# Cross-attention block with layer norms and a top-two mixture of experts

A Trainium2 kernel in raw Bass, and a series of changes to it. Each change is traced through the code, then its result is given.

The kernel handles 2048 tokens as 16 tiles of 128, in four groups of four tiles. The tensor engine (PE) does projections, scores, transposes and expert products into eight PSUM banks. The scalar engine copies PSUM out and evaluates exponentials and Silu, the vector engine does maxima, normalisation and routing, and gpsimd builds block operands and powers. Each of these four engines runs its own `step` on the same skewed schedule, with steps 0 to 3 and 12 to 15 unrolled and 4 to 11 in a loop of two bodies of four steps, before the expert slots begin. Named semaphores, counted per tile, group, half or expert unit, order every hand-over between engines, and most per-tile buffers come in pairs chosen by the tile's parity.

## The inputs

The reference program's inputs, by name, type and shape:

~~~text
x: float32 [32, 64, 128]
ctx_1024: float32 [32, 64, 128]
mask_Bx1x1xS2_bk0: bool [32, 1, 1, 64]
L0_xattn_Wq: float32 [128, 128]
L0_xattn_Wk: float32 [128, 128]
L0_xattn_Wv: float32 [128, 128]
L0_xattn_Wo: float32 [128, 128]
L0_ffn_router_w: float32 [16, 128]
L0_ffn_router_bias: float32 [16]
L0_ffn_up_proj: float32 [16, 128, 64]
L0_ffn_gate_proj: float32 [16, 128, 64]
L0_ffn_down_proj: float32 [16, 64, 128]
L0_ffn_sh_gate: float32 [128, 128]
L0_ffn_sh_up: float32 [128, 128]
L0_ffn_sh_down: float32 [128, 128]
~~~

## The kernel

This version passes the check below. Parts that the changes do not touch are left out, as marked.

~~~python
from contextlib import ExitStack
import numpy as np
import concourse.bass as bass
from concourse import mybir
F32 = mybir.dt.float32
F32R = mybir.dt.float32r
BF16 = mybir.dt.bfloat16
U8 = mybir.dt.uint8
U32 = mybir.dt.uint32
ALU = mybir.AluOpType
ACT = mybir.ActivationFunctionType
AX_X = mybir.AxisListType.X
P = 128
BATCHES, S, D = 32, 64, 128
HEADS, DK = 16, 8
TOKENS = BATCHES * S
TILES = TOKENS // P
BPT = P // S
HG = HEADS // 2
ROWS = HG * DK
PAIRS = HEADS // 2
DV = DK + 1
PW = 32
EXPERTS, E_DIM = 16, 64
EPAIRS = EXPERTS // 2
UNITS = EPAIRS + 1
GT = 4
GROUPS = TILES // GT
GN = GT * P
LN_EPS = 1e-5
W_MOE = 3 * UNITS * P
W_UNIT = 3 * P
W_STEP = W_MOE // TILES
W_FIRST = 4 * W_STEP
CB_BUFS = 4
SCORE_SCALE = float(DK) ** 0.5
def build_program(nc, x, x_t, ctx_t, mask_row, mask_half, mask_col, w_att, router_bias, w_moe, consts, out):
    stack = ExitStack()
    with stack:
        def sb(name, shape, dt=F32):
            return stack.enter_context(nc.sbuf_tensor(name, shape, dt))
        def sem(name):
            return stack.enter_context(nc.semaphore(name))
# ... lines 44 to 63 left out
        comb_dram = nc.dram_tensor("comb_rows", (2, EXPERTS, TOKENS // 2), F32, kind="Internal").ap()
# ... lines 65 to 87 left out
        exp_scale = sb("exp_scale", [P, TILES])
        neg_half = sb("neg_half", [P, GT])
        eps_sb = sb("eps_sb", [P, GT])
        pause = sb("pause", [P, 8])
        q_blk = [sb(f"q_blk{p}", [P, 2, BPT, S]) for p in range(2)]
        k_blk = [sb(f"k_blk{p}", [P, 2, HG, S]) for p in range(2)]
        v_blk = [sb(f"v_blk{p}", [P, BPT, PAIRS, PW]) for p in range(2)]
        pvt_sb = sb("pvt_sb", [P, 2 * P])
        smax = [sb(f"smax{p}", [P, HEADS]) for p in range(2)]
        prob = [sb(f"prob{p}", [P, HEADS * S]) for p in range(2)]
        prob_t = [sb(f"prob_t{p}", [P, PAIRS, P]) for p in range(2)]
        inv_den = [sb(f"inv_den{p}", [P, HEADS]) for p in range(2)]
        att = [sb(f"att{p}", [P, HEADS, DK]) for p in range(2)]
        att_t = [sb(f"att_t{p}", [P, P]) for p in range(2)]
# ... lines 102 to 124 left out
        banks = [stack.enter_context(nc.psum_tensor(f"bank{i}", [P, GN], F32)) for i in range(8)]
# ... lines 126 to 167 left out
        s_score = [sem(f"s_score{g}") for g in range(2)]
        s_max = [sem(f"s_max{g}") for g in range(2)]
        s_sub = [sem(f"s_sub{g}") for g in range(2)]
        s_exp = [sem(f"s_exp{g}") for g in range(2)]
        s_pt = [sem(f"s_pt{h}") for h in range(2)]
        s_pt_sb = [sem(f"s_pt_sb{h}") for h in range(2)]
        s_pvt = sem("s_pvt")
        s_pvt_sb = sem("s_pvt_sb")
        s_pv = sem("s_pv")
        s_vwide = sem("s_vwide")
        s_iden = sem("s_iden")
        s_att = sem("s_att")
        s_at = sem("s_at")
        s_at_sb = sem("s_at_sb")
        s_wo = sem("s_wo")
        s_x1 = sem("s_x1")
# ... lines 184 to 197 left out
        s_top_v = sem("s_top_v")
        s_top_i = sem("s_top_i")
        s_top_f = sem("s_top_f")
        s_route = [sem(f"s_route{h}") for h in range(2)]
        s_tanh = sem("s_tanh")
        s_w_top = sem("s_w_top")
        s_marked = sem("s_marked")
        s_ct = sem("s_ct")
        s_ct_sb = sem("s_ct_sb")
        s_gate = sem("s_gate")
        s_up = sem("s_up")
        s_comb_out = [sem(f"s_comb_out{h}") for h in range(2)]
        s_cb = [sem(f"s_cb{k}") for k in range(CB_BUFS)]
# ... lines 211 to 222 left out
        wqc_ps = banks[0][:, 0:D]
        v_ps, q_ps = banks[2:4]
        k_ps = [banks[1], banks[4]]
        count_ps = banks[7]
        score_ps = banks[5:7]
        pt_ps = [banks[7], banks[0]]
        pvt_ps = banks[1][:, 0:2 * P]
        pv_ps = banks[1][:, 2 * P:]
        at_ps, wo_ps, tail_ps = (bank[:, 0:P] for bank in banks[2:5])
        gate_ps = [banks[5], banks[7]]
        up_ps = [banks[6], banks[0]]
        ct_ps = banks[2][:, 2 * P:3 * P]
        moe_ps = banks[3]
        yt_ps = banks[4]
        yt_half = [banks[4], banks[1]]
        LEAD, TRAIL = -1, 3
        STEPS = 4
        def peel(step, t):
            step(t, t % 2, lambda lag: 0 <= t - lag < TILES)
        def pipeline(eng, step):
            start = TRAIL + 1
            bodies = (TILES - 2 - start) // STEPS
            end = start + bodies * STEPS
            for t in range(LEAD + 1, start):
                peel(step, t)
            with eng.Fori(0, bodies) as i:
                for k in range(STEPS):
                    step(i * STEPS + (start + k), (start + k) % 2, lambda lag: True)
            for t in range(end, TILES):
                peel(step, t)
        def expert_slots(eng, slot, first):
            for m in range(first, UNITS):
                slot(0, m)
            with eng.Fori(0, GROUPS - 1) as i:
                for m in range(UNITS):
                    slot(i + 1, m)
            for m in range(2):
                slot(GROUPS, m)
        def exists(g, m, back=0):
            n = g * UNITS + m - back if isinstance(g, int) else 0
            return 0 <= n < GROUPS * UNITS
        def back_to_buffer(m):
            return {0: 1, 1: 3}.get(m, 2)
        def last_half(h):
            first = (GROUPS - 1) * GT + h * GT // 2
            return slice(first, first + GT // 2)
        def hid_pieces(g, m):
            last_unit = isinstance(g, int) and (g, m) == (GROUPS, 0)
            return [slice(h * GN // 2, (h + 1) * GN // 2) for h in range(2)] if last_unit else [slice(0, GN)]
        def wait_hid(eng, g, m):
            if m == 0:
                eng.wait_ge(s_hid_u, g * UNITS + 1)
            elif m > 0:
                eng.wait_ge(s_hid, g * EPAIRS + m)
            else:
                eng.wait_ge(s_hid, g * EPAIRS + (m + 1))
        def combined(eng, ops, half, written):
            tiles = slice(half * TILES // 2, (half + 1) * TILES // 2)
            eng.wait_ge(s_w_top, half + 1)
            eng.wait_ge(s_marked, half + 1)
            for k, dst in ((0, comb[half]), (1, comb_b[half])):
                last = ops.tensor_tensor(dst[:, :, :], dst[:, :, :],
                                         w_top[:, tiles, k].rearrange("p (o t) -> p o t", o=1)
                                         .broadcast_to([P, EXPERTS, TILES // 2]), ALU.mult)
            last.then_inc(written, 1)
            eng.wait_ge(written, 1)
            ops.tensor_tensor(comb[half][:, :, :], comb[half][:, :, :], comb_b[half][:, :, :], ALU.add).then_inc(written, 1)
        def w_slice(w, u, kind):
            c = (3 * u + kind) * P
            return w[:, c:c + P]
        block = stack.enter_context(nc.Block())
        @block.sync
        def _(sp):
            sp.dma_start(consts_sb[:, :], consts).then_inc(s_const, 16)
            sp.dma_start(w_att_sb[:, :], w_att).then_inc(s_wproj, 16)
            for g in range(GROUPS):
                cols = slice(g * GN, (g + 1) * GN)
                sp.dma_start(ctxt_sb[:, cols], ctx_t[:, cols]).then_inc(s_ctxt[g], 16)
                if g > 0:
                    tiles = slice((g - 1) * GT, g * GT)
                    sp.dma_start(x_sb[:, tiles, :], x_view[:, tiles, :]).then_inc(s_x[g - 1], 16)
            sp.dma_start(x_sb[:, 3 * GT:, :], x_view[:, 3 * GT:, :]).then_inc(s_x[3], 16)
            sp.dma_start(w_moe_sb[:, 0:W_FIRST], w_moe[:, 0:W_FIRST]).then_inc(s_wmoe[0], 16)
            sp.dma_start(w_moe_sb[:, W_FIRST:], w_moe[:, W_FIRST:]).then_inc(s_wmoe[1], 16)
            def result_out(n):
                sp.wait_ge(s_y, n + 1)
                tiles = slice(n * GT, (n + 1) * GT) if n < GROUPS - 1 else last_half(n - (GROUPS - 1))
                sp.dma_start(out_view[:, tiles, :], x_sb[:, tiles, :]).then_inc(s_out, 16)
            def weights_out(half):
                sp.wait_ge(s_ct_sb, half + 1)
                sp.dma_start(comb_dram[half].rearrange("e (t n) -> (e t) n", n=P), comb_row[half][:, :])\
                    .then_inc(s_comb_out[half], 16)
                sp.wait_ge(s_comb_out[half], 16)
            def weights_of_pair(g, pair):
                n = g * EPAIRS + pair
                if n >= CB_BUFS:
                    sp.wait_ge(s_hid, n - CB_BUFS + 1)
                cols = slice(g % 2 * GN, (g % 2 + 1) * GN)
                for e in range(2):
                    sp.dma_start(cb[n % CB_BUFS][e * E_DIM:(e + 1) * E_DIM, :],
                                 comb_dram[g // 2, 2 * pair + e:2 * pair + e + 1, cols].broadcast_to([E_DIM, GN]))\
                        .then_inc(s_cb[n % CB_BUFS], 16)
# ... lines 325 to 334 left out
        @block.gpsimd
        def _(pool):
            nc.gpsimd.memset(half_sb[:, :], 0.5).then_inc(s_half, 1)
            nc.gpsimd.memset(neg_half[:, :], -0.5).then_inc(s_half, 1)
            nc.gpsimd.memset(eps_sb[:, :], LN_EPS).then_inc(s_half, 1)
            nc.gpsimd.memset(neg_mean_sb[:, :], -1.0 / D).then_inc(s_half, 1)
            for p in range(2):
                nc.gpsimd.memset(v_blk[p][:, :, :, :].rearrange("p b j w -> p (b j w)"), 0.0).then_inc(s_vwide, 1)
            nc.gpsimd.memset(v_all[:, TILES // 2:, :, :, :, :].rearrange("p t b j e d -> p (t b j e d)"), 0.0)\
                .then_inc(s_zero[1], 1)
            pool.wait_ge(s_half, 4)
            def rstd1_of(g):
                p = g % 2
                tiles = slice(g * GT, (g + 1) * GT)
                pool.wait_ge(s_veps1, g + 1)
                nc.gpsimd.tensor_tensor(rstd1[p][:, :], veps1[p][:, :], neg_half[:, :], ALU.pow).then_inc(s_rstd1, 1)
                pool.wait_ge(s_rstd1, g + 1)
                pool.wait_ge(s_any, 2)
                nc.gpsimd.tensor_tensor(exp_scale[:, tiles], rstd1[p][:, :], any_scale[:, tiles],
                                        ALU.mult).then_inc(s_escale, 1)
            def mask_ctx(g):
                cols = slice(g * GN, (g + 1) * GN)
                pool.wait_ge(s_ctxt[g], 16)
                pool.wait_ge(s_share_row, g + 1)
                nc.gpsimd.tensor_tensor(ctxt_sb[:, cols], ctxt_sb[:, cols], share_row[:, cols],
                                        ALU.mult).then_inc(s_ctxv, 1)
            def q_block(t, p, first):
                if not first:
                    pool.wait_ge(s_score[1], t - 1)
                nc.gpsimd.tensor_tensor(
                    q_blk[p][:, :, :, :],
                    q_all[:, bass.ds(t, 1), :, :].rearrange("p o g (c s) -> p (o g) c s", c=1).broadcast_to([P, 2, BPT, S]),
                    half_mask_sb.rearrange("p (o b e) -> p o b e", o=1, e=1).broadcast_to([P, 2, BPT, S]), ALU.mult)
            def k_blocks(t, p):
                for g in range(2):
                    last = nc.gpsimd.tensor_tensor(
                        k_blk[p][:, g, :, :],
                        k_all[:, bass.ds(t, 1), g, :].broadcast_to([P, HG, S]),
                        hmask_sb.rearrange("p (h o) -> p h o", o=1).broadcast_to([P, HG, S]), ALU.mult)
                last.then_inc(s_blk, 1)
# ... lines 375 to 385 left out
            LOW_WEIGHTS = ((0, 1, 2), (3, 4), (5, 6), (7, 8))
            def low_weights(u):
                cols = slice(u * W_UNIT, (u + 1) * W_UNIT)
                pool.wait_ge(s_w_hi, min(TILES, -(-(u + 1) * W_UNIT // W_STEP)))
                nc.gpsimd.tensor_tensor(w_lo[:, cols], w_moe_sb[:, cols], w_hi[:, cols].bitcast(F32),
                                        ALU.subtract).then_inc(s_w_lo, 1)
            def step(t, p, on):
                if isinstance(t, int) and t <= TRAIL:
                    pool.wait_ge(s_q_sb, (t + 2) // GT + 1)
                    pool.wait_ge(s_k_sb, (t + 2) // GT + 1)
                if on(-2):
                    q_block(t + 2, p, first=False)
                if on(2):
                    pool.wait_ge(s_mv2, t - 1)
                    nc.gpsimd.tensor_tensor(veps2[p][:, :], mv2[p][:, 1:2], eps_sb[:, 0:1], ALU.add).then_inc(s_veps2, 1)
                    pool.wait_ge(s_veps2, t - 1)
                    nc.gpsimd.tensor_tensor(rstd2[p][:, :], veps2[p][:, :], neg_half[:, 0:1],
                                            ALU.pow).then_inc(s_rstd2, 1)
                    pool.wait_ge(s_rstd2, t - 1)
                    pool.wait_ge(s_nmean2, t - 1)
                    nc.gpsimd.tensor_tensor(bias2[p][:, :], neg_mean2[p][:, :], rstd2[p][:, :], ALU.mult).then_inc(s_bias2, 1)
                if on(-2):
                    k_blocks(t + 2, p)
                    if isinstance(t, int) and t < GROUPS - 1:
                        rstd1_of(t + 1)
                    if isinstance(t, int) and t == TRAIL:
                        pool.wait_ge(s_q_sb, GROUPS)
                        pool.wait_ge(s_k_sb, GROUPS)
                elif t - (TILES - 2) < len(LOW_WEIGHTS):
                    for u in LOW_WEIGHTS[t - (TILES - 2)]:
                        low_weights(u)
                if on(2):
                    cols = bass.ds((t - 2) * P, P)
                    pool.wait_ge(s_xt2_hi, t - 1)
                    nc.gpsimd.tensor_tensor(xt2_lo[:, cols], xt2[p][:, :], xt2_hi[:, cols].bitcast(F32),
                                            ALU.subtract).then_inc(s_xt2_lo, 1)
# ... lines 422 to 426 left out
        def _(act):
            act.dma_start(mcol8[:, :], mask_col).then_inc(s_mask_col, 16)
            act.dma_start(mrow8[:, 0:GN], mask_row[:, 0:GN].broadcast_to([P, GN])).then_inc(s_mask_row[0], 16)
            act.dma_start(xt_sb[:, 0:GN], x_t[:, 0:GN]).then_inc(s_xtin[0], 16)
            act.wait_ge(s_half, 1)
            nc.scalar.copy(pause[:, 0:1], half_sb[:, 0:1])
            act.dma_start(mrow8[:, GN:], mask_row[:, GN:].broadcast_to([P, TOKENS - GN])).then_inc(s_mask_row[1], 16)
            for g in range(1, GROUPS):
                cols = slice(g * GN, (g + 1) * GN)
# ... lines 436 to 453 left out
            def queries_out(g):
                act.wait_ge(s_q, g + 1)
                nc.scalar.copy(q_all[:, g * GT:(g + 1) * GT, :, :].rearrange("p t g s -> p g t s"),
                               q_ps[:, :].rearrange("p (g t s) -> p g t s", g=2, t=GT)).then_inc(s_q_sb, 1)
            def keys_out(g):
                act.wait_ge(s_k, g + 1)
                nc.scalar.copy(k_all[:, g * GT:(g + 1) * GT, :, :].rearrange("p t g s -> p g t s"),
                               k_ps[g % 2][:, :].rearrange("p (g t s) -> p g t s", g=2, t=GT)).then_inc(s_k_raw, 1)
            def values_out(g):
                act.wait_ge(s_v, g + 1)
                for b in range(BPT):
                    for e in range(2):
                        last = nc.scalar.copy(
                            v_all[e * S:(e + 1) * S, g * GT:(g + 1) * GT, b, :, e, 0:DK],
                            v_ps[b * S:(b + 1) * S, :].rearrange("p (t j e d) -> p t j e d", t=GT, e=2, d=DK)[:, :, :, e, :])
                last.then_inc(s_v_sb, 1)
            def step(t, p, on):
                q = 1 - p
                if isinstance(t, int) and t == TILES - 4:
                    tanh_of(0)
                if isinstance(t, int) and t == TILES - 1:
                    weights_to_sbuf(0)
                if isinstance(t, int) and t == 0:
                    act.wait_ge(s_wmoe[0], 16)
                if isinstance(t, int) and t == TRAIL:
                    act.wait_ge(s_wmoe[1], 16)
                if on(-1):
                    if isinstance(t, int) and t < 0:
                        act.wait_ge(s_vwide, 2)
                        act.wait_ge(s_vden, 2)
                        act.wait_ge(s_v_sb, 1)
                    elif isinstance(t, int) and t == 0:
                        act.wait_ge(s_v_sb, GROUPS)
                    nc.scalar.copy(v_blk[q][:, :, :, 0:2 * DV].rearrange("p b j w -> p (b j) w"),
                                   v_all[:, bass.ds(t + 1, 1), :, :, :, :].rearrange("p o b j e d -> p (o b j) (e d)"))\
                        .then_inc(s_vblk, 1)
                if on(0):
                    cols = bass.ds(t * W_STEP, W_STEP)
                    nc.scalar.copy(w_hi[:, cols], w_moe_sb[:, cols]).then_inc(s_w_hi, 1)
                def transposed(h):
                    act.wait_ge(s_pt[h], t + 1)
                    nc.scalar.copy(prob_t[p][:, h * GT:(h + 1) * GT, :],
                                   pt_ps[h][:, :].rearrange("p (j q) -> p j q", q=P)).then_inc(s_pt_sb[h], 1)
                def exponentials(g):
                    act.wait_ge(s_escale, min((t + 1) // GT + 1, GROUPS) if isinstance(t, int) else GROUPS)
                    act.wait_ge(s_sub[g], t + 2)
                    nc.scalar.activation(prob[q][:, g * GN:(g + 1) * GN], prob[q][:, g * GN:(g + 1) * GN], ACT.Exp,
                                         scale=exp_scale[:, bass.ds(t + 1, 1)]).then_inc(s_exp[g], 1)
                if on(0):
                    transposed(0)
                if on(2):
                    act.wait_ge(s_bias2, t - 1)
                    nc.scalar.activation(xn2[p][:, :], x_sb[:, bass.ds(t - 2, 1), :].rearrange("p o d -> p (o d)"),
                                         ACT.Identity, scale=rstd2[p][:, :], bias=bias2[p][:, :]).then_inc(s_xn2, 1)
                if on(1):
                    act.wait_ge(s_at, t)
                    nc.scalar.copy(att_t[q][:, :], at_ps[:, 0:P]).then_inc(s_at_sb, 1)
                if on(0):
                    transposed(1)
                if on(2):
                    act.wait_ge(s_xt2, t - 1)
                    cols = bass.ds((t - 2) * P, P)
                    nc.scalar.copy(xt2[p][:, :], tail_ps[:, 0:P])
                    nc.scalar.copy(xt2_hi[:, cols], tail_ps[:, 0:P]).then_inc(s_xt2_hi, 1)
                if on(-1):
                    exponentials(0)
                if on(0):
                    act.wait_ge(s_pvt, t + 1)
                    nc.scalar.copy(pvt_sb[:, :], pvt_ps).then_inc(s_pvt_sb, 1)
                if on(-1):
                    exponentials(1)
            def weights_to_sbuf(half):
                act.wait_ge(s_ct, half + 1)
                nc.scalar.copy(comb_row[half][:, :], ct_ps).then_inc(s_ct_sb, 1)
            def tanh_of(half):
                tiles = slice(half * TILES // 2, (half + 1) * TILES // 2)
                act.wait_ge(s_top_f, (half + 1) * TILES // 2)
                nc.scalar.activation(half_tanh[:, tiles], gap[:, tiles], ACT.Tanh, scale=0.5).then_inc(s_tanh, 1)
                act.wait_ge(s_tanh, half + 1)
                for k, sign in ((0, -0.5), (1, 0.5)):
                    last = nc.scalar.activation(w_top[:, tiles, k], half_tanh[:, tiles], ACT.Identity, scale=sign,
                                                bias=half_sb[:, 0:1])
                last.then_inc(s_w_top, 1)
            for g in range(GROUPS):
                queries_out(g)
                if g == GROUPS - 2:
                    peel(step, LEAD)
                keys_out(g)
                if g == 0:
                    shares()
                values_out(g)
            def silu(g, m):
                n, r = g * UNITS + m, m % 2
                act.wait_ge(s_gate, n + 1)
                if exists(g, m, back=2):
                    act.wait_ge(s_hid_u, n - back_to_buffer(m) + 1)
                nc.scalar.activation(sig[r][:, :], gate_ps[r][:, :], ACT.Silu).then_inc(s_sig, 1)
            def high_part(g, m):
                n, k = g * UNITS + m, (m - 1) % 3
                wait_hid(act, g, m - 1)
                if exists(g, m, back=4):
                    act.wait_ge(s_down, n - 3)
                for cols in hid_pieces(g, m):
                    nc.scalar.copy(hid_hi[k][:, cols], hid[k][:, cols]).then_inc(s_hid_hi, 1)
            def slot(g, m):
                if m == 2 and exists(g, m, back=UNITS):
                    act.wait_ge(s_down, g * UNITS)
                    nc.scalar.copy(moe_t[:, :], moe_ps[:, :]).then_inc(s_moe_sb, 1)
                if exists(g, m):
                    silu(g, m)
# ... lines 564 to 583 left out
        def _(dve):
            def norm1(g, p):
                dve.wait_ge(s_x[g], 16)
                for i in range(GT):
                    nc.vector.bn_stats(stats1[p][:, i, :], x_sb[:, g * GT + i, :]).then_inc(s_stat1, 1)
                dve.wait_ge(s_stat1, (g + 1) * GT)
                for i in range(GT):
                    last = nc.vector.bn_aggr(mv1[p][:, i, :], stats1[p][:, i, :])
                last.then_inc(s_mv1, 1)
                dve.wait_ge(s_mv1, g + 1)
                if g >= 2:
                    dve.wait_ge(s_rstd1, g - 1)
                nc.vector.tensor_scalar(veps1[p][:, :], mv1[p][:, :, 1], LN_EPS, None, ALU.add).then_inc(s_veps1, 1)
# ... lines 597 to 606 left out
            def share_rows(g):
                cols = slice(g * GN, (g + 1) * GN)
                nc.vector.tensor_tensor(
                    share_row[:, cols].rearrange("p (c s) -> p c s", s=S),
                    share_top[:, g * GT * BPT:(g + 1) * GT * BPT].rearrange("p (c o) -> p c o", o=1)
                    .broadcast_to([P, GT * BPT, S]),
                    mrow8[:, cols].rearrange("p (c s) -> p c s", s=S), ALU.subtract).then_inc(s_share_row, 1)
# ... lines 614 to 626 left out
            for b in range(BPT):
                rows = slice(b * S, (b + 1) * S)
                nc.vector.tensor_scalar(any_scale[rows, :], count_half[rows, :, b], 0.0, SCORE_SCALE, ALU.is_gt,
                                        ALU.mult).then_inc(s_any, 1)
            dve.wait_ge(s_nhalf, 2)
            nc.vector.reciprocal(inv_half[:, :], n_half[:, :]).then_inc(s_ihalf, 1)
            dve.wait_ge(s_mask_row[1], 16)
            share_rows(1)
            def keys(g):
                p = g % 2
                tiles = slice(g * GT, (g + 1) * GT)
                dve.wait_ge(s_k_raw, g + 1)
                nc.vector.tensor_reduce(key_sum[p][:, :, :], k_all[:, tiles, :, :], AX_X, ALU.add).then_inc(s_ksum, 1)
                dve.wait_ge(s_ksum, g + 1)
                if g == 0:
                    dve.wait_ge(s_ihalf, 1)
                    dve.wait_ge(s_mask_half, 32)
                nc.vector.tensor_tensor(key_mean[p][:, :, :], key_sum[p][:, :, :],
                                        inv_half[:, tiles].rearrange("p (t o) -> p t o", o=1).broadcast_to([P, GT, 2]),
                                        ALU.mult).then_inc(s_kmean, 1)
                dve.wait_ge(s_kmean, g + 1)
                nc.vector.copy_predicated(
                    k_all[:, tiles, :, :],
                    mhalf8[:, tiles, :].rearrange("p t (o s) -> p t o s", o=1).broadcast_to([P, GT, 2, S]),
                    key_mean[p][:, :, :].rearrange("p t (g o) -> p t g o", o=1).broadcast_to([P, GT, 2, S])).then_inc(s_k_sb, 1)
            def top_two(half):
                experts_marked(half)
            def experts_marked(half):
                tiles = slice(half * TILES // 2, (half + 1) * TILES // 2)
                shape = [P, EXPERTS, TILES // 2]
                iota_bc = iota_sb.rearrange("p (e o) -> p e o", o=1).broadcast_to(shape)
                dve.wait_ge(s_top_f, (half + 1) * TILES // 2)
                for k, dst in ((0, comb[half]), (1, comb_b[half])):
                    last = nc.vector.tensor_tensor(
                        dst[:, :, :], iota_bc, top_f[:, tiles, k].rearrange("p (o t) -> p o t", o=1).broadcast_to(shape),
                        ALU.is_equal)
                last.then_inc(s_marked, 1)
            def step(t, p, on):
                q = 1 - p
                if on(2):
                    x1 = x_sb[:, bass.ds(t - 2, 1), :].rearrange("p o d -> p (o d)")
                    dve.wait_ge(s_wo, t - 1)
                    nc.vector.tensor_tensor(x1, x1, wo_ps[:, 0:D], ALU.add).then_inc(s_x1, 1)
                if on(3):
                    dve.wait_ge(s_logit, t - 2)
                    nc.vector.tensor_tensor(logit[q][:, :], tail_ps[:, 0:EXPERTS], bias_sb[:, :],
                                            ALU.add).then_inc(s_logit_sb, 1)
                if on(2):
                    dve.wait_ge(s_x1, t - 1)
# ... lines 676 to 691 left out
                if on(2):
                    dve.wait_ge(s_mv2, t - 1)
                    nc.vector.tensor_scalar(neg_mean2[p][:, :], mv2[p][:, 0:1], -1.0, None, ALU.mult).then_inc(s_nmean2, 1)
                if on(3):
                    dve.wait_ge(s_top_i, t - 2)
                    nc.vector.tensor_copy(top_f[:, tile, :].rearrange("p o k -> p (o k)"),
                                          top_i[q][:, 0:2]).then_inc(s_top_f, 1)
                def row_max(g):
                    dve.wait_ge(s_score[g], t + 2)
                    nc.vector.tensor_reduce(smax[q][:, g * HG:(g + 1) * HG],
                                            score_ps[g][:, :].rearrange("p (h s) -> p h s", s=S), AX_X,
                                            ALU.max).then_inc(s_max[g], 1)
                if on(-1):
                    row_max(0)
                if on(1):
                    pv = pv_ps.rearrange("p (j w) -> p j w", w=PW)[:, :, 0:2 * DV].rearrange("p j (e d) -> p j e d", e=2)
                    dve.wait_ge(s_pv, t)
                    nc.vector.reciprocal(inv_den[q][:, :].rearrange("p (j e) -> p j e", e=2), pv[:, :, :, DK]).then_inc(s_iden, 1)
                    dve.wait_ge(s_iden, t)
                    nc.vector.tensor_tensor(
                        att[q][:, :, :].rearrange("p (j e) d -> p j e d", e=2), pv[:, :, :, 0:DK],
                        inv_den[q][:, :].rearrange("p (j e o) -> p j e o", e=2, o=1).broadcast_to([P, PAIRS, 2, DK]),
                        ALU.mult).then_inc(s_att, 1)
                if on(-1):
                    for g in range(2):
# ... lines 717 to 720 left out
                            prob[q][:, g * GN:(g + 1) * GN].rearrange("p (h s) -> p h s", s=S),
                            score_ps[g][:, :].rearrange("p (h s) -> p h s", s=S),
                            smax[q][:, g * HG:(g + 1) * HG].rearrange("p (h o) -> p h o", o=1).broadcast_to([P, HG, S]),
                            ALU.subtract).then_inc(s_sub[g], 1)
                if isinstance(t, int) and t == LEAD:
                    keys(1)
                    keys(2)
                if isinstance(t, int) and t == 0:
                    norm1(2, 0)
                if isinstance(t, int) and t == 1:
                    keys(3)
                if isinstance(t, int) and t == 2:
                    norm1(3, 1)
                if isinstance(t, int) and t == TILES - 4:
                    experts_marked(0)
                if isinstance(t, int) and t == TILES - 3:
                    combined(dve, nc.vector, 0, s_route[0])
            keys(0)
            share_rows(2)
            share_rows(3)
            norm1(0, 0)
            norm1(1, 1)
            peel(step, LEAD)
            dve.wait_ge(s_bias, 16)
            def result(g):
                rows = x_sb[:, bass.ds(g * GT, GT), :]
                dve.wait_ge(s_yt, g + 1)
                nc.vector.tensor_tensor(rows, yt_ps[:, :].rearrange("p (t d) -> p t d", d=D), rows,
                                        ALU.add).then_inc(s_y, 1)
            def product(g, m):
                n, r = g * UNITS + m, m % 2
                dve.wait_ge(s_sig, n + 1)
                dve.wait_ge(s_up, n + 1)
                dst = hid_u[r] if m > 0 else hid[m % 3]
                nc.vector.tensor_tensor(dst[:, :], sig[r][:, :], up_ps[r][:, :], ALU.mult).then_inc(s_hid_u, 1)
            def low_part(g, m):
                n, k = g * UNITS + m, (m - 1) % 3
                if exists(g, m, back=4):
                    dve.wait_ge(s_down, n - 3)
                for h, cols in enumerate(hid_pieces(g, m)):
                    dve.wait_ge(s_hid_hi, n + h)
                    nc.vector.tensor_tensor(hid_lo[k][:, cols], hid[k][:, cols], hid_hi[k][:, cols].bitcast(F32),
                                            ALU.subtract).then_inc(s_hid_lo, 1)
            def weighted(g, m):
                n, r = g * UNITS + m, m % 2
                dve.wait_ge(s_hid_u, n + 1)
                k = (m - 1) % CB_BUFS
                dve.wait_ge(s_cb[k], 32 * (g * (EPAIRS // CB_BUFS) + (m - 1) // CB_BUFS + 1))
                nc.vector.tensor_tensor(hid[m % 3][:, :], hid_u[r][:, :], cb[k][:, :], ALU.mult).then_inc(s_hid, 1)
            def slot(g, m):
                if exists(g, m):
                    product(g, m)
                if exists(g, m, back=1):
                    low_part(g, m)
                if exists(g, m) and m > 0:
                    weighted(g, m)
                if m == 3 and exists(g, m, back=UNITS):
                    result(g - 1)
# ... lines 779 to 798 left out
        def _(pe):
            def keep_busy(products):
                for _ in range(products):
                    nc.tensor.matmul(score_ps[0][:, 0:P], half_sb[:, :], half_sb[:, :], start=True, stop=True)
# ... lines 803 to 811 left out
            def heads_of(out, w, src, g):
                cols = src[:, g * GN:(g + 1) * GN].rearrange("p (t b s) -> p t b s", b=BPT, s=S)
                for hg in range(2):
                    for b in range(BPT):
                        last = nc.tensor.matmul(out[b * ROWS:(b + 1) * ROWS, hg * GT * S:(hg + 1) * GT * S],
                                                w[:, hg * ROWS:(hg + 1) * ROWS], cols[:, :, b, :], start=True, stop=True)
                return last
            def queries(g):
                if g == 0:
                    pe.wait_ge(s_wqc_sb, 1)
                else:
                    pe.wait_ge(s_q_sb, g)
                pe.wait_ge(s_xtin[g], 16)
                heads_of(q_ps, wqc_sb, xt_sb, g).then_inc(s_q, 1)
            def keys_values(g):
# ... lines 827 to 830 left out
                if g >= 2:
                    pe.wait_ge(s_k_raw, g - 1)
                heads_of(k_ps[g % 2], wk_sb, ctxt_sb, g).then_inc(s_k, 1)
                if g > 0:
                    pe.wait_ge(s_v_sb, g)
                for i in range(GT):
                    c = g * GN + i * P
                    last = nc.tensor.matmul(v_ps[:, i * P:(i + 1) * P], ctxt_sb[:, c:c + P], wv_sb, start=True, stop=True)
                last.then_inc(s_v, 1)
            def values_as_rows(t):
                pe.wait_ge(s_pvt_sb, t + 1)
                for g in range(2):
                    last = nc.tensor.transpose(pv_ps[:, g * P:(g + 1) * P], pvt_sb[:, g * P:(g + 1) * P], ident_sb)
                last.then_inc(s_pv, 1)
            def attention_transposed(t, p):
                pe.wait_ge(s_att, t + 1)
                nc.tensor.transpose(at_ps, att[p][:, :, :].rearrange("p h d -> p (h d)"), ident_sb).then_inc(s_at, 1)
            def output_projection(t, p):
                pe.wait_ge(s_at_sb, t + 1)
                nc.tensor.matmul(wo_ps, att_t[p][:, :], wo_sb, start=True, stop=True).then_inc(s_wo, 1)
            def norm_transposed(t, p):
                pe.wait_ge(s_xn2, t + 1)
                if not (isinstance(t, int) and t < 1):
                    pe.wait_ge(s_logit_sb, t)
                nc.tensor.transpose(tail_ps, xn2[p][:, :], ident_sb).then_inc(s_xt2, 1)
            def router(t, p):
                pe.wait_ge(s_xt2_hi, t + 1)
                nc.tensor.matmul(tail_ps[:, 0:EXPERTS], xt2[p][:, :], wr_sb, start=True, stop=True).then_inc(s_logit, 1)
            def step(t, p, on):
                q = 1 - p
                once = isinstance(t, int)
                def transposes(h):
                    pe.wait_ge(s_exp[h], t + 1)
                    for j in range(GT):
                        c = (h * GT + j) * P
                        last = nc.tensor.transpose(pt_ps[h][:, j * P:(j + 1) * P], prob[p][:, c:c + P], ident_sb)
                    last.then_inc(s_pt[h], 1)
                def values(h):
                    pe.wait_ge(s_pt_sb[h], t + 1)
                    for c in range(GT):
                        j = h * GT + c
                        for b in range(BPT):
                            last = nc.tensor.matmul(
                                pvt_ps[c * PW:(c + 1) * PW, h * P + b * S:h * P + (b + 1) * S], v_blk[p][:, b, j, :],
                                prob_t[p][:, j, b * S:(b + 1) * S], start=True, stop=True, tile_position=(0, c * PW))
                    return last
                def scores(g):
                    if not (once and t < 0):
                        pe.wait_ge(s_sub[g], t + 1)
                    nc.tensor.matmul(score_ps[g][:, :], q_blk[q][:, g, :, :].rearrange("p b s -> p (b s)"),
                                     k_blk[q][:, g, :, :].rearrange("p h s -> p (h s)"), start=True,
                                     stop=True).then_inc(s_score[g], 1)
                if on(-1):
                    pe.wait_ge(s_blk, t + 2)
                    scores(0)
                else:
                    pe.wait_ge(s_sub[0], TILES)
                    gate(0, 0)
                    weights_as_rows(0)
                if on(1):
                    if once and t == 1:
                        pe.wait_ge(s_v_sb, GROUPS)
                        pe.wait_ge(s_q_sb, GROUPS)
                        pe.wait_ge(s_k_raw, GROUPS)
                    values_as_rows(t - 1)
                if on(0):
                    transposes(0)
                if on(-1):
                    scores(1)
                else:
                    pe.wait_ge(s_sub[1], TILES)
# ... lines 902 to 911 left out
                    output_projection(t - 1, q)
                if on(0):
                    if once and t == 0:
                        pe.wait_ge(s_k_raw, GROUPS - 1)
                    pe.wait_ge(s_vblk, t + 1)
                    values(0)
                    values(1).then_inc(s_pvt, 1)
                if on(2):
                    router(t - 2, p)
            for g in range(GROUPS):
                queries(g)
                if g == GROUPS - 2:
                    peel(step, LEAD)
                keys_values(g)
            def three_products(out, w_parts, moving_parts, start, stop):
                (wh, wl), (mh, ml) = w_parts, moving_parts
                for k, (w, moving) in enumerate(((wh, mh), (wh, ml), (wl, mh))):
                    last = nc.tensor.matmul(out, w, moving, start=start and k == 0, stop=stop and k == 2)
                return last
            def sums_as_rows():
                for k in range(GT):
                    last = nc.tensor.transpose(yt_ps[:, k * P:(k + 1) * P], moe_t[:, k * P:(k + 1) * P], ident_sb)
                last.then_inc(s_yt, 1)
            def weights_as_rows(half):
                pe.wait_ge(s_route[half], 2)
                nc.tensor.transpose(ct_ps, comb[half][:, :, :].rearrange("p e t -> p (e t)"), ident_sb).then_inc(s_ct, 1)
            def gate(g, m):
                n, r = g * UNITS + m, m % 2
                if m == 0:
                    pe.wait_ge(s_xt2_lo, g * GT + GT)
                if isinstance(g, int):
                    pe.wait_ge(s_w_lo, m + 1)
                if exists(g, m, back=2):
                    pe.wait_ge(s_sig, n - back_to_buffer(m) + 1)
                three_products(gate_ps[r][:, :], (w_slice(w_hi, m, 0), w_slice(w_lo, m, 0)), x_parts(g),
                               True, True).then_inc(s_gate, 1)
            def up(g, m):
                n, r = g * UNITS + m, m % 2
                if exists(g, m, back=2):
                    pe.wait_ge(s_hid_u, n - back_to_buffer(m) + 1)
                three_products(up_ps[r][:, :], (w_slice(w_hi, m, 1), w_slice(w_lo, m, 1)), x_parts(g),
                               True, True).then_inc(s_up, 1)
            def x_parts(g):
                return xt2_hi[:, bass.ds(g * GN, GN)], xt2_lo[:, bass.ds(g * GN, GN)]
            def slot(g, m):
                if exists(g, m):
                    gate(g, m)
                    up(g, m)
                down(g, m)
                if isinstance(g, int) and (g, m) == (0, UNITS - 1):
                    weights_as_rows(1)
            def down(g, m):
                n = g * UNITS + m
                if exists(g, m, back=2):
# ... lines 966 to 970 left out
                    for h, cols in enumerate(hid_pieces(g, m - 1)):
                        pe.wait_ge(s_hid_lo, n - 1 + h)
                        last = three_products(moe_ps[:, cols], (w_slice(w_hi, u, 2), w_slice(w_lo, u, 2)),
                                              (hid_hi[u % 3][:, cols], hid_lo[u % 3][:, cols]), u == 0,
                                              u == UNITS - 1 and cols.stop == GN)
                    last.then_inc(s_down, 1)
                    if u == 0 and exists(g, m, back=UNITS):
                        sums_as_rows()
            pipeline(pe, step)
            gate(0, 1)
            values_as_rows(TILES - 1)
            up(0, 1)
            attention_transposed(TILES - 1, 1)
            gate(0, 2)
            norm_transposed(TILES - 2, 0)
            output_projection(TILES - 1, 1)
            router(TILES - 2, 0)
# ... lines 988 to 995 left out
            for h in range(2):
                pe.wait_ge(s_moe_sb, GROUPS + h)
                for k in range(GT // 2):
                    c = (h * GT // 2 + k) * P
                    last = nc.tensor.transpose(yt_half[h][:, k * P:(k + 1) * P], moe_t[:, c:c + P], ident_sb)
                last.then_inc(s_yt, 1)
def host_layout(inputs):
    a = {k: np.asarray(v) for k, v in inputs.items()}
# ... lines 1004 to 1007 left out
    def pairs(w):
        return w.transpose(1, 0, 2).reshape(D, EPAIRS, P)
# ... lines 1010 to 1019 left out
    iota = np.tile(np.arange(EXPERTS, dtype=np.float32), (P, 1))
# ... lines 1021 to 1028 left out
def kernel(**inputs):
# ... lines 1030 to 1033 left out
    args = {n: nc.dram_tensor(n, a.shape, mybir.dt.from_np(a.dtype), kind="ExternalInput").ap()
            for n, a in arrays.items()}
    out = nc.dram_tensor("out", (TOKENS, D), F32, kind="ExternalOutput").ap()
# ... lines 1037 to 1040 left out
~~~

## The check

Each version is built for the chip and then run in the instruction-level simulator with its race detector on. The run must end, and the outputs must be finite and agree with the reference within bounds. A version can fail by a data race (a PSUM bank conflict among them), a semaphore race, a deadlock, NaN or inf, wrong values, a read of memory that it has not written, or a refusal by the build. The simulator fills memory that was never written with NaN and refuses most reads of bytes that still belong to an earlier tile.

## Change 1, to the kernel above

~~~diff
--- before.py
+++ after.py
@@ -201,7 +201,6 @@
         s_route = [sem(f"s_route{h}") for h in range(2)]
         s_tanh = sem("s_tanh")
         s_w_top = sem("s_w_top")
-        s_marked = sem("s_marked")
         s_ct = sem("s_ct")
         s_ct_sb = sem("s_ct_sb")
         s_gate = sem("s_gate")
@@ -279,7 +278,6 @@
         def combined(eng, ops, half, written):
             tiles = slice(half * TILES // 2, (half + 1) * TILES // 2)
             eng.wait_ge(s_w_top, half + 1)
-            eng.wait_ge(s_marked, half + 1)
             for k, dst in ((0, comb[half]), (1, comb_b[half])):
                 last = ops.tensor_tensor(dst[:, :, :], dst[:, :, :],
                                          w_top[:, tiles, k].rearrange("p (o t) -> p o t", o=1)
@@ -479,7 +477,6 @@
                     act.wait_ge(s_wmoe[1], 16)
                 if on(-1):
                     if isinstance(t, int) and t < 0:
-                        act.wait_ge(s_vwide, 2)
                         act.wait_ge(s_vden, 2)
                         act.wait_ge(s_v_sb, 1)
                     elif isinstance(t, int) and t == 0:
@@ -529,11 +526,6 @@
                 tiles = slice(half * TILES // 2, (half + 1) * TILES // 2)
                 act.wait_ge(s_top_f, (half + 1) * TILES // 2)
                 nc.scalar.activation(half_tanh[:, tiles], gap[:, tiles], ACT.Tanh, scale=0.5).then_inc(s_tanh, 1)
-                act.wait_ge(s_tanh, half + 1)
-                for k, sign in ((0, -0.5), (1, 0.5)):
-                    last = nc.scalar.activation(w_top[:, tiles, k], half_tanh[:, tiles], ACT.Identity, scale=sign,
-                                                bias=half_sb[:, 0:1])
-                last.then_inc(s_w_top, 1)
             for g in range(GROUPS):
                 queries_out(g)
                 if g == GROUPS - 2:
@@ -651,16 +643,22 @@
                     key_mean[p][:, :, :].rearrange("p t (g o) -> p t g o", o=1).broadcast_to([P, GT, 2, S])).then_inc(s_k_sb, 1)
             def top_two(half):
                 experts_marked(half)
+                weights_of_two(half)
             def experts_marked(half):
                 tiles = slice(half * TILES // 2, (half + 1) * TILES // 2)
                 shape = [P, EXPERTS, TILES // 2]
                 iota_bc = iota_sb.rearrange("p (e o) -> p e o", o=1).broadcast_to(shape)
                 dve.wait_ge(s_top_f, (half + 1) * TILES // 2)
                 for k, dst in ((0, comb[half]), (1, comb_b[half])):
-                    last = nc.vector.tensor_tensor(
-                        dst[:, :, :], iota_bc, top_f[:, tiles, k].rearrange("p (o t) -> p o t", o=1).broadcast_to(shape),
-                        ALU.is_equal)
-                last.then_inc(s_marked, 1)
+                    nc.vector.tensor_tensor(dst[:, :, :], iota_bc,
+                                            top_f[:, tiles, k].rearrange("p (o t) -> p o t", o=1).broadcast_to(shape),
+                                            ALU.is_equal)
+            def weights_of_two(half):
+                tiles = slice(half * TILES // 2, (half + 1) * TILES // 2)
+                dve.wait_ge(s_tanh, half + 1)
+                for k, sign in ((0, -0.5), (1, 0.5)):
+                    last = nc.vector.tensor_scalar(w_top[:, tiles, k], half_tanh[:, tiles], sign, 0.5, ALU.mult, ALU.add)
+                last.then_inc(s_w_top, 1)
             def step(t, p, on):
                 q = 1 - p
                 if on(2):
@@ -724,22 +722,22 @@
                             ALU.subtract).then_inc(s_sub[g], 1)
                 if isinstance(t, int) and t == LEAD:
                     keys(1)
-                    keys(2)
-                if isinstance(t, int) and t == 0:
-                    norm1(2, 0)
-                if isinstance(t, int) and t == 1:
-                    keys(3)
-                if isinstance(t, int) and t == 2:
-                    norm1(3, 1)
+                    norm1(1, 1)
+                if isinstance(t, int) and 0 <= t <= TRAIL:
+                    g = 2 + t // 2
+                    if t % 2 == 0:
+                        keys(g)
+                    else:
+                        norm1(g, g % 2)
                 if isinstance(t, int) and t == TILES - 4:
                     experts_marked(0)
+                    weights_of_two(0)
                 if isinstance(t, int) and t == TILES - 3:
                     combined(dve, nc.vector, 0, s_route[0])
             keys(0)
             share_rows(2)
             share_rows(3)
             norm1(0, 0)
-            norm1(1, 1)
             peel(step, LEAD)
             dve.wait_ge(s_bias, 16)
             def result(g):
~~~

The change moves the `w_top` computation from the scalar to the vector engine, drops `s_marked` and the scalar engine's `s_vwide` wait, and reschedules some `keys` and `norm1` calls. Two things are to be checked: whether the zeroing of `v_blk` is ordered before the scalar engine's first copy into it, and whether the `comb` and `comb_b` writes in `experts_marked` are complete before `combined` reads them.

Two gpsimd memsets zero `v_blk`, and they are queued before any `mask_ctx` call. Each Q7 core takes instructions in turn, and a Pool instruction ends when all eight cores are done (the Trainium skill, GPSIMD Engine Reference), so the end of `mask_ctx(1)` covers both memsets. PE's `keys_values(1)` reads the `ctxt_sb` columns rewritten there. The kernel above has no race on them, and `mask_ctx` waits for the DMA and `s_share_row`, not for `s_k` or `s_v`, so the write comes first. `values_out(1)` waits for `s_v` before step `LEAD`, so the zeroing precedes the first copy.

`weights_of_two` follows `experts_marked` on the strict-FIFO vector queue, at step 12 and inside `top_two`. `s_w_top` rises with its last `tensor_scalar`, so `s_w_top` at `half + 1` covers both marked buffers.

After the moves, `rstd1_of(3)` in gpsimd step 2 needs `norm1(3, 1)` of vector step 3. That step's scores need `s_blk` at 5, which `k_blocks` raises just ahead of `rstd1_of(3)`, so no circle forms.

Verdict: it passes the check.

Result: the version passed the check.

## Change 2, to the kernel above

~~~diff
--- before.py
+++ after.py
@@ -91,8 +91,7 @@
         pause = sb("pause", [P, 8])
         q_blk = [sb(f"q_blk{p}", [P, 2, BPT, S]) for p in range(2)]
         k_blk = [sb(f"k_blk{p}", [P, 2, HG, S]) for p in range(2)]
-        v_blk = [sb(f"v_blk{p}", [P, BPT, PAIRS, PW]) for p in range(2)]
-        pvt_sb = sb("pvt_sb", [P, 2 * P])
+        v_blk = [sb(f"v_blk{p}", [P, BPT, PAIRS, 2 * DV]) for p in range(2)]
         smax = [sb(f"smax{p}", [P, HEADS]) for p in range(2)]
         prob = [sb(f"prob{p}", [P, HEADS * S]) for p in range(2)]
         prob_t = [sb(f"prob_t{p}", [P, PAIRS, P]) for p in range(2)]
@@ -171,10 +170,7 @@
         s_exp = [sem(f"s_exp{g}") for g in range(2)]
         s_pt = [sem(f"s_pt{h}") for h in range(2)]
         s_pt_sb = [sem(f"s_pt_sb{h}") for h in range(2)]
-        s_pvt = sem("s_pvt")
-        s_pvt_sb = sem("s_pvt_sb")
         s_pv = sem("s_pv")
-        s_vwide = sem("s_vwide")
         s_iden = sem("s_iden")
         s_att = sem("s_att")
         s_at = sem("s_at")
@@ -226,8 +222,7 @@
         count_ps = banks[7]
         score_ps = banks[5:7]
         pt_ps = [banks[7], banks[0]]
-        pvt_ps = banks[1][:, 0:2 * P]
-        pv_ps = banks[1][:, 2 * P:]
+        pv_ps = banks[1][:, 0:PAIRS * 2 * DV]
         at_ps, wo_ps, tail_ps = (bank[:, 0:P] for bank in banks[2:5])
         gate_ps = [banks[5], banks[7]]
         up_ps = [banks[6], banks[0]]
@@ -338,8 +333,6 @@
             nc.gpsimd.memset(neg_half[:, :], -0.5).then_inc(s_half, 1)
             nc.gpsimd.memset(eps_sb[:, :], LN_EPS).then_inc(s_half, 1)
             nc.gpsimd.memset(neg_mean_sb[:, :], -1.0 / D).then_inc(s_half, 1)
-            for p in range(2):
-                nc.gpsimd.memset(v_blk[p][:, :, :, :].rearrange("p b j w -> p (b j w)"), 0.0).then_inc(s_vwide, 1)
             nc.gpsimd.memset(v_all[:, TILES // 2:, :, :, :, :].rearrange("p t b j e d -> p (t b j e d)"), 0.0)\
                 .then_inc(s_zero[1], 1)
             pool.wait_ge(s_half, 4)
@@ -479,12 +472,13 @@
                     act.wait_ge(s_wmoe[1], 16)
                 if on(-1):
                     if isinstance(t, int) and t < 0:
-                        act.wait_ge(s_vwide, 2)
                         act.wait_ge(s_vden, 2)
                         act.wait_ge(s_v_sb, 1)
                     elif isinstance(t, int) and t == 0:
                         act.wait_ge(s_v_sb, GROUPS)
-                    nc.scalar.copy(v_blk[q][:, :, :, 0:2 * DV].rearrange("p b j w -> p (b j) w"),
+                    if not (isinstance(t, int) and t < 1):
+                        act.wait_ge(s_pv, t)
+                    nc.scalar.copy(v_blk[q][:, :, :, :].rearrange("p b j w -> p (b j) w"),
                                    v_all[:, bass.ds(t + 1, 1), :, :, :, :].rearrange("p o b j e d -> p (o b j) (e d)"))\
                         .then_inc(s_vblk, 1)
                 if on(0):
@@ -517,9 +511,6 @@
                     nc.scalar.copy(xt2_hi[:, cols], tail_ps[:, 0:P]).then_inc(s_xt2_hi, 1)
                 if on(-1):
                     exponentials(0)
-                if on(0):
-                    act.wait_ge(s_pvt, t + 1)
-                    nc.scalar.copy(pvt_sb[:, :], pvt_ps).then_inc(s_pvt_sb, 1)
                 if on(-1):
                     exponentials(1)
             def weights_to_sbuf(half):
@@ -704,7 +695,7 @@
                 if on(-1):
                     row_max(0)
                 if on(1):
-                    pv = pv_ps.rearrange("p (j w) -> p j w", w=PW)[:, :, 0:2 * DV].rearrange("p j (e d) -> p j e d", e=2)
+                    pv = pv_ps.rearrange("p (j e d) -> p j e d", e=2, d=DV)
                     dve.wait_ge(s_pv, t)
                     nc.vector.reciprocal(inv_den[q][:, :].rearrange("p (j e) -> p j e", e=2), pv[:, :, :, DK]).then_inc(s_iden, 1)
                     dve.wait_ge(s_iden, t)
@@ -837,11 +828,6 @@
                     c = g * GN + i * P
                     last = nc.tensor.matmul(v_ps[:, i * P:(i + 1) * P], ctxt_sb[:, c:c + P], wv_sb, start=True, stop=True)
                 last.then_inc(s_v, 1)
-            def values_as_rows(t):
-                pe.wait_ge(s_pvt_sb, t + 1)
-                for g in range(2):
-                    last = nc.tensor.transpose(pv_ps[:, g * P:(g + 1) * P], pvt_sb[:, g * P:(g + 1) * P], ident_sb)
-                last.then_inc(s_pv, 1)
             def attention_transposed(t, p):
                 pe.wait_ge(s_att, t + 1)
                 nc.tensor.transpose(at_ps, att[p][:, :, :].rearrange("p h d -> p (h d)"), ident_sb).then_inc(s_at, 1)
@@ -871,8 +857,10 @@
                         j = h * GT + c
                         for b in range(BPT):
                             last = nc.tensor.matmul(
-                                pvt_ps[c * PW:(c + 1) * PW, h * P + b * S:h * P + (b + 1) * S], v_blk[p][:, b, j, :],
-                                prob_t[p][:, j, b * S:(b + 1) * S], start=True, stop=True, tile_position=(0, c * PW))
+                                pv_ps[b * S:(b + 1) * S, j * 2 * DV:(j + 1) * 2 * DV],
+                                prob_t[p][:, j, b * S:(b + 1) * S],
+                                v_blk[p][:, b, j, :],
+                                start=True, stop=True)
                     return last
                 def scores(g):
                     if not (once and t < 0):
@@ -887,12 +875,10 @@
                     pe.wait_ge(s_sub[0], TILES)
                     gate(0, 0)
                     weights_as_rows(0)
-                if on(1):
-                    if once and t == 1:
-                        pe.wait_ge(s_v_sb, GROUPS)
-                        pe.wait_ge(s_q_sb, GROUPS)
-                        pe.wait_ge(s_k_raw, GROUPS)
-                    values_as_rows(t - 1)
+                if once and t == 1:
+                    pe.wait_ge(s_v_sb, GROUPS)
+                    pe.wait_ge(s_q_sb, GROUPS)
+                    pe.wait_ge(s_k_raw, GROUPS)
                 if on(0):
                     transposes(0)
                 if on(-1):
@@ -915,7 +901,7 @@
                         pe.wait_ge(s_k_raw, GROUPS - 1)
                     pe.wait_ge(s_vblk, t + 1)
                     values(0)
-                    values(1).then_inc(s_pvt, 1)
+                    values(1).then_inc(s_pv, 1)
                 if on(2):
                     router(t - 2, p)
             for g in range(GROUPS):
@@ -978,7 +964,6 @@
                         sums_as_rows()
             pipeline(pe, step)
             gate(0, 1)
-            values_as_rows(TILES - 1)
             up(0, 1)
             attention_transposed(TILES - 1, 1)
             gate(0, 2)
~~~

The change makes `values` write row-major products straight into `pv_ps`, removing the `pvt_sb` copy, the `values_as_rows` transposes and the padding of `v_blk`. Two things are to be checked: whether the vector engine has finished reading one tile's `pv_ps` before `values` writes the next, and whether each `v_blk` buffer is overwritten only after the matmuls that read it have completed.

The vector engine reads tile t-1 from `pv_ps` with `reciprocal` and the multiply that raises `s_att` to t. `attention_transposed` waits for that count and raises `s_at`; the scalar engine waits for `s_at` and raises `s_at_sb` to t. `output_projection(t - 1, q)` waits for `s_at_sb` and stands ahead of `values(0)` in PE step t, so both reads end before tile t is written. For tile 0, `pe.wait_ge(s_k_raw, GROUPS - 1)` covers the keys that used bank 1.

Scalar step t refills the `v_blk` buffer last read by tile t-1's 16 products. Matmuls complete in program order (the Trainium skill, TensorE: Matmul & The Clock Gate), so the increment on `values(1)` covers all 16 and makes `s_pv` equal t. `act.wait_ge(s_pv, t)` precedes the copy from step 1 on; steps -1 and 0 fill buffers not yet read. Those products need `s_pt_sb` at t, raised in scalar step t-1, so the wait ends. Each copy writes 2 * 8 * 18 = 288 columns, the whole buffer, so no zeroing is needed.

Verdict: it passes the check.

Result: the version passed the check.

## Change 3, on top of change 1

~~~diff
--- before.py
+++ after.py
@@ -404,8 +404,8 @@
                     nc.gpsimd.tensor_tensor(bias2[p][:, :], neg_mean2[p][:, :], rstd2[p][:, :], ALU.mult).then_inc(s_bias2, 1)
                 if on(-2):
                     k_blocks(t + 2, p)
-                    if isinstance(t, int) and t < GROUPS - 1:
-                        rstd1_of(t + 1)
+                    if isinstance(t, int) and t in (0, 2, TRAIL):
+                        rstd1_of(1 + (t + 1) // 2)
                     if isinstance(t, int) and t == TRAIL:
                         pool.wait_ge(s_q_sb, GROUPS)
                         pool.wait_ge(s_k_sb, GROUPS)
@@ -477,6 +477,7 @@
                     act.wait_ge(s_wmoe[1], 16)
                 if on(-1):
                     if isinstance(t, int) and t < 0:
+                        act.wait_ge(s_vwide, 2)
                         act.wait_ge(s_vden, 2)
                         act.wait_ge(s_v_sb, 1)
                     elif isinstance(t, int) and t == 0:
~~~

The change moves the in-loop `rstd1_of` calls to steps 0, 2 and `TRAIL`, and adds a scalar-engine wait on `s_vwide` before the first `v_blk` copy. Two things are to be checked: whether `norm1` can raise `s_veps1` for each `rstd1_of` call without needing gpsimd work queued behind it, and whether each group's `exp_scale` columns and `s_escale` count arrive for the `exponentials` that need them.

The moved calls are `rstd1_of(1)` at gpsimd step 0, `rstd1_of(2)` at step 2 and `rstd1_of(3)` at step 3. They wait for `s_veps1` at 2, 3 and 4, raised by `norm1(1, 1)` at the end of vector step `LEAD`, `norm1(2, 0)` at the end of step 1 and `norm1(3, 1)` at the end of step 3. Those three steps read scores that need `s_blk` at 1, 3 and 5, from `k_blocks` of tiles 0, 2 and 4; tiles 2 and 4 belong to gpsimd steps 0 and 2. `norm1(3, 1)` also waits for `s_rstd1` at 2, which `rstd1_of(1)` gave in step 0. All of this gpsimd work stands ahead of the call that waits.

`exponentials` in scalar step t serves tile t+1. Up to t = 2 it asks for `s_escale` at 1, and at t = 3 for 2, which `rstd1_of(1)` supplies with columns 4 to 7. From t = 4 it asks for 4. `rstd1_of(3)` supplies that in gpsimd step 3, and vector step 3, on which it depends, needs exponentials from scalar steps up to 2 only. `act.wait_ge(s_vwide, 2)` matches the two `v_blk` memsets.

Verdict: it passes the check.

Result: the version passed the check.

## Change 4, on top of change 2

~~~diff
--- before.py
+++ after.py
@@ -20,7 +20,6 @@
 ROWS = HG * DK
 PAIRS = HEADS // 2
 DV = DK + 1
-PW = 32
 EXPERTS, E_DIM = 16, 64
 EPAIRS = EXPERTS // 2
 UNITS = EPAIRS + 1
@@ -476,8 +475,6 @@
                         act.wait_ge(s_v_sb, 1)
                     elif isinstance(t, int) and t == 0:
                         act.wait_ge(s_v_sb, GROUPS)
-                    if not (isinstance(t, int) and t < 1):
-                        act.wait_ge(s_pv, t)
                     nc.scalar.copy(v_blk[q][:, :, :, :].rearrange("p b j w -> p (b j) w"),
                                    v_all[:, bass.ds(t + 1, 1), :, :, :, :].rearrange("p o b j e d -> p (o b j) (e d)"))\
                         .then_inc(s_vblk, 1)
~~~

The change deletes the constant `PW` and removes the scalar engine's wait on `s_pv` before it copies the next tile into `v_blk`. Two things are to be checked: whether the remaining waits order the matmuls of `values` that read a `v_blk` buffer before the copy that overwrites it, and whether no remaining line refers to `PW`.

PE step 0 reads `v_blk[0]` in the matmuls of `values(0)` and `values(1)` for tile 0, and the last of them raises `s_pv` to 1. Scalar step 1 has p = 1 and q = 0, so its first copy writes tile 2 into that same `v_blk[0]`. With t equal to 1, neither the branch for `t < 0` nor the one for `t == 0` applies, and no wait stands in front of the copy.

What the scalar engine knows of PE by then comes from step 0. `transposed(1)` waited for `s_pt[1]` at 1, and `exponentials(1)` for `s_sub[1]` at 2, which follows `scores(1)`. `values(1)` itself needs the `s_pt_sb[1]` that `transposed(1)` raises, so `s_pt[1]` belongs to work ahead of the products. `act.wait_ge(s_at, t)` comes after the copy. The copy is thus unordered against the first product of `values(0)`, and on a chip tile 2's values could replace tile 0's during the multiplication.

The printed uses of `PW` are all gone from the version it starts from; deleting the constant leaves this order unchanged.

Verdict: it fails with a data race.

Result: the version failed with a data race.

~~~text
RaceCondition: Single-core race (core 0)
WRITE(v_blk0) without proper synchronization with prior op READ(v_blk0) which is PE instruction #77, but this WRITE is only synchronized with PE instructions through #76.
Prior Instruction I-2034 :  PE Matmult wait:S[s_pt_sb0]>=1 out=[dt.float32@bank1_set:[[512, 64], [1, 18]]] in=[dt.float32@v_blk0_set:[[288, 128], [1, 18]], dt.float32@prob_t0_set:[[1024, 128], [1, 64]]] start_tensor_calc=True stop_tensor_calc=True tile_size=(128, 64) tile_position=(0, 0) 
Current Instruction I-594 : ACT TensorCopy out=[dt.float32@v_blk0_set:[[288, 128], [1, 288]]] in=[dt.float32@v_all_set+576:[[4608, 128], [1, 288]]]  update:S[s_vblk]++1
~~~
